# Two transformer layers: product-key expert FFN, then sorted top-one mixture of experts

A Trainium2 kernel in raw Bass, and a series of changes to it. Each change is traced through the code, then its result is given.

The kernel runs 16 batches of 256 tokens through two layers in raw engine streams ordered by explicit semaphores. Layer 1's attention for batch `i - 1` is interleaved with layer 0 for batch `i` in one `body(i, j)` each on tensor, scalar and vector, and `xall` holds the residual for all 32 token tiles. After the batches, the vector engine computes sorted destinations, `pool` scatters `xn1all` rows into `xsorted`, and 39 sorted tiles pass through the expert FFN in 13 rounds of three. In that phase sync loads `xs`, tensor transposes and multiplies, scalar applies Gelu and stores `ys` to `ysorted`, and vector copies weights and adds the bias. Each ring slot has its own DMA semaphore, and `f_xT_ps`, `f_xT`, `f_w1`, `f_h_ps`, `f_h`, `f_y_ps` and `f_y` order the engines tile by tile before the gather and final add.

## The inputs

The reference program's inputs, by name, type and shape:

~~~text
L0_attn_hidden_states: float32 [16, 256, 128]
L0_attn_Wq: float32 [128, 128]
L0_attn_bq: float32 [128]
L0_attn_Wk: float32 [128, 128]
L0_attn_bk: float32 [128]
L0_attn_Wv: float32 [128, 128]
L0_attn_bv: float32 [128]
L0_ffn_w_q: float32 [2048, 128]
L0_ffn_keys: float32 [8, 32, 2, 128]
L0_ffn_expert_down: float32 [1024, 128]
L0_ffn_expert_up: float32 [1024, 128]
L0_ffn_norm_w: float32 [128]
L1_attn_wq: float32 [128, 128]
L1_attn_wk: float32 [128, 128]
L1_attn_wv: float32 [128, 128]
L1_attn_wo: float32 [128, 128]
L1_ffn_gate_w: float32 [128, 8]
L1_ffn_w1: float32 [8, 128, 512]
L1_ffn_b1: float32 [8, 512]
L1_ffn_w2: float32 [8, 512, 128]
L1_ffn_b2: float32 [8, 128]
~~~

## The kernel

This version passes the check below. Parts that the changes do not touch are left out, as marked.

~~~python
from contextlib import ExitStack
import concourse.bass as bass
from concourse import mybir
F32 = mybir.dt.float32
BF16 = mybir.dt.bfloat16
I32 = mybir.dt.int32
U32 = mybir.dt.uint32
ALU = mybir.AluOpType
ACT = mybir.ActivationFunctionType
AX_X = mybir.AxisListType.X
P = 128
D = 128
B, S = 16, 256
TB = S // P
NT = B * TB
LAND = 64
PH, NKEYS, TOPK = 8, 32, 8
NEXP = NKEYS * NKEYS
EC = NEXP // P
NH, HD = 16, 8
NE, FF = 8, 512
FC = FF // P
ST = NT + NE - 1
SLOTS = 6
HB = 64
QPART = (0, 1, 2, 0, 0, 1)
KPART = (0, 1, 0, 2, 1, 0)
UNITS = TB * PH
RING = 3
ZC = 256
C_IDENT, C_POOL, C_MASKQ, C_MASKK, C_TRI = 0, 128, 256, 384, 512
C_COS, C_SIN = 640, 896
C_IOTA8, C_IOTAST = 1152, 1160
C_SEL = C_IOTAST + ST
C_ALL = C_SEL + NH * P
C_STAY = C_SEL
def shape_constants(np):
# ... lines 38 to 47 left out
    for t in range(TB):
        for base, tab in ((C_COS, np.cos(ang)), (C_SIN, np.sin(ang))):
            rows = np.tile(tab[t * P:(t + 1) * P], (1, 2 * NH)).astype(np.float32)
            rows[:, :NH * HD // 2] *= np.float32(1.0 / np.sqrt(np.float32(HD)))
            c[:, base + P * t:base + P * (t + 1)] = rows
    c[:, C_IOTA8:C_IOTA8 + NE] = np.arange(NE)
    c[:, C_IOTAST:C_IOTAST + ST] = np.arange(ST)
    for h in range(NH):
        for half in (0, HB):
            c[half + 3 * h:half + 3 * h + 3, C_SEL + P * h:C_SEL + P * (h + 1)] = 1.0
    return c
class Marks:
    def __init__(self, eng, sem, base):
        self.eng, self.sem, self.base, self.n = eng, sem, base, 0
    def did(self, ins):
        ins.then_inc(self.sem, 1)
        self.n += 1
        return self.n
    def need(self, n):
        self.eng.wait_ge(self.sem, self.base + n)
def bc(ap, axis, n):
    ap = ap.unsqueeze(axis)
    return ap.broadcast_to([n if k == axis else s for k, s in enumerate(ap.shape)])
def build(nc, x, Wq, bq, Wk, bk, Wv, bv, w_q, keys, e_down, e_up, norm_w, wq1, wk1, wv1, wo1,
          gate_w, w1, b1, w2, b2, consts, out):
    with ExitStack() as ctx:
        def sb(name, shape, dt=F32):
            return ctx.enter_context(nc.sbuf_tensor(name, shape, dt))
        def sem(name):
            return ctx.enter_context(nc.semaphore(name))
        bank = [ctx.enter_context(nc.psum_tensor(f"bank{k}", [P, 512], F32)) for k in range(8)]
# ... lines 79 to 99 left out
        b2_sb = sb("b2_sb", [P, NE * D])
        xall = sb("xall", [P, NT * D])
        xn1all = sb("xn1all", [P, NT * D])
        onehot = sb("onehot", [P, NT * NE])
        esum = sb("esum", [P, NT])
        st = sb("st", [P, TB, 6])
        mv = sb("mv", [P, TB, 2])
# ... lines 107 to 152 left out
        QT = sb("QT", [P, NH // 2, TB * P], BF16)
        KT = sb("KT", [P, NH // 2, TB * P], BF16)
        smax = sb("smax", [P, TB, NH])
        srest = sb("srest", [P, TB, NH])
        nmp = sb("nmp", [P, TB, 2, HB], BF16)
        nm = nmp[:, :, 0, 0:3 * NH].rearrange("p t (h r) -> p t h r", r=3)
        nmT = sb("nmT", [P, TB * P], BF16)
        pT = sb("pT", [P, 3, 384])
        orec = sb("orec", [P, TB, NH])
        o_sb = sb("o_sb", [P, TB, D])
        oT = sb("oT", [P, TB * P])
        rank = sb("rank", [P, NT * NE])
        tot = sb("tot", [P, NT * NE])
        incl = sb("incl", [P, NE, NT])
        ntile_i = sb("ntile_i", [P, NE], I32)
        ntile = sb("ntile", [P, NE])
        nincl = sb("nincl", [P, NE])
        dest = sb("dest", [P, NT])
        dest_u = sb("dest_u", [P, NT], U32)
        tcmp = sb("tcmp", [P, ST, NE])
        tile_e = sb("tile_e", [P, ST])
        tile_ei = sb("tile_ei", [P, ST], I32)
        xs = sb("xs", [P, RING, D])
        xsT = sb("xsT", [P, RING, P])
        hT = hid[:, 0:RING, :].rearrange("p k (c q) -> p k c q", q=P)
        w1e = m[:, :, 0:FF]
        ys = hc[:, 0, 0:RING * D].rearrange("p (k d) -> p k d", d=D)
        yg = sb("yg", [P, 4, D])
        fin = pair[:, 0].rearrange("p (a b) c -> p a (b c)", a=4)
        zero = sb("zero", [P, ZC])
        tick = sb("tick", [P, 1])
        xsorted = nc.dram_tensor("xsorted", [ST * P, D], F32, kind="Internal").ap()
        ysorted = nc.dram_tensor("ysorted", [ST * P, D], F32, kind="Internal").ap()
        S_ = {n: sem(n) for n in (
            "loaded_consts", "loaded_x", "loaded_setup", "loaded_w", "pe_setup", "act_setup", "dve_setup",
            "v_setup",
            "l0_v", "l0_norm", "l0_xrT_ps", "l0_xrT", "l0_qkv_ps", "l0_sim_ps", "l0_z", "l0_zmax",
            "l0_exp", "l0_sims", "l0_kv", "l0_kl_ps", "l0_kl", "l0_g_ps", "l0_g", "l0_m_ps", "l0_m",
            "l0_att_ps", "l0_att", "l0_mask", "l0_coef", "l0_down_ps", "l0_hid", "l0_cT_ps", "l0_hc",
            "l0_up_ps", "l0_x1", "l0_xn1", "l0_xn1T_ps", "l0_xn1T", "l0_kept",
            "l1_v", "l1_qkv_ps", "l1_qkv", "l1_lgneg", "l1_lgsum", "l1_part", "l1_rest", "l1_low",
            "l1_split", "l1_T_ps", "l1_T", "l1_s_ps", "l1_max", "l1_nm", "l1_nmT_ps", "l1_nmT", "l1_p_ps", "l1_p",
            "l1_pv", "l1_o", "l1_oT_ps", "l1_oT", "l1_wo_ps", "l1_x2",
            "r_v", "zeroed", "r_rank_ps", "r_dest", "r_te", "scattered", "f_x", "f_xT_ps", "f_w1", "f_xT", "f_h_ps",
            "f_h", "f_y_ps", "f_y", "f_stored", "gathered", "final", "out_stored")}
        s = type("Semaphores", (), S_)
        tile_loaded = [sem(f"tile_loaded{k}") for k in range(RING)]
        tile_stored = [sem(f"tile_stored{k}") for k in range(RING)]
        gathered = [sem(f"gathered{k}") for k in range(4)]
        out_stored = [sem(f"out_stored{k}") for k in range(4)]
        def since(e, which, i, per, n):
            if isinstance(i, int) and i * per + n - per <= 0:
                return
            e.wait_ge(which, i * per + (n - per))
        def apart(e):
            e.wait_ge(s.dve_setup, 1)
        N_L0V, N_L1V = 71, 23
        block = ctx.enter_context(nc.Block())
        @block.sync
        def _(sp):
            sp.dma_start(cst[:], consts[:, 0:C_STAY]).then_inc(s.loaded_consts, 16)
            sp.dma_start(sel_rows, consts[:, C_SEL:C_ALL]).then_inc(s.loaded_consts, 16)
            xv = x.rearrange("b (t p) d -> p (b t) d", p=P)
            xs_ = xall[:].rearrange("p (n d) -> p n d", d=D)
            for q in range(4):
                sp.dma_start(xs_[:, q * 8:(q + 1) * 8, :], xv[:, q * 8:(q + 1) * 8, :]).then_inc(s.loaded_x, 16)
            for k, (w, b) in enumerate(((Wq, bq), (Wk, bk), (Wv, bv))):
                sp.dma_start(wqkv0[:, k * D:(k + 1) * D], w).then_inc(s.loaded_setup, 16)
                sp.dma_start(bqkv0[:, k * D:(k + 1) * D], b.rearrange("(o d) -> o d", o=1).broadcast_to([P, D])).then_inc(s.loaded_setup, 16)
            for k, w in enumerate((wq1, wk1, wv1)):
                sp.dma_start(wqkvg1[:, k * D:(k + 1) * D], w).then_inc(s.loaded_setup, 16)
            sp.dma_start(wqkvg1[:, 3 * D:], gate_w).then_inc(s.loaded_setup, 16)
            sp.dma_start(wo_sb[:], wo1).then_inc(s.loaded_setup, 16)
            sp.wait_ge(s.scattered, 16 * NT)
            for k in range(RING):
                sp.dma_start(xs[:, k, :], xsorted[k * P:(k + 1) * P, :]).then_inc(tile_loaded[k], 16)
            with sp.Fori(1, ST // RING) as r:
                for k in range(RING):
                    since(sp, s.f_xT_ps, r, RING, k + 1)
                    sp.dma_start(xs[:, k, :], xsorted[bass.ds(r * (RING * P) + k * P, P), :]).then_inc(tile_loaded[k], 16)
        @block.gpsimd
        def _(pool):
            pool.dma_start(key_rows, keys.rearrange("h k s d -> (h k s) d").rearrange("(c p) d -> p c d", p=P)).then_inc(s.loaded_w, 16)
            pool.dma_start(wqp, w_q.rearrange("(c p) d -> p c d", p=P)).then_inc(s.loaded_w, 16)
            pool.dma_start(down_rows, e_down.rearrange("(c p) d -> p c d", p=P)).then_inc(s.loaded_w, 16)
            pool.dma_start(up[:], e_up.rearrange("(c p) d -> p c d", p=P)).then_inc(s.loaded_w, 16)
            pool.dma_start(nw[:], norm_w.rearrange("(d o) -> d o", o=1)).then_inc(s.loaded_w, 16)
            pool.dma_start(b1_rows[:], b1.rearrange("e (c p) -> (e c) p", p=P)).then_inc(s.loaded_w, 16)
            pool.dma_start(w1_sb[:].rearrange("p (e f) -> p e f", e=NE), w1.rearrange("e d f -> d e f")).then_inc(s.loaded_w, 16)
            pool.dma_start(w2_sb[:].rearrange("p (e d) -> p e d", d=D), w2.rearrange("e (c p) d -> p (e c) d", p=P)).then_inc(s.loaded_w, 16)
            pool.dma_start(b2_sb[:], b2.rearrange("(o e) d -> o (e d)", o=1).broadcast_to([P, NE * D])).then_inc(s.loaded_w, 16)
            pool.wait_ge(s.dve_setup, 1)
            xz = xsorted.rearrange("(p r) d -> p (r d)", p=P)
            done = 0
            while done < ST * D:
                n = min(ZC, ST * D - done)
                pool.dma_start(xz[:, done:done + n], zero[:, 0:n]).then_inc(s.zeroed, 16)
                done += n
            def layer0(i):
                for u in range(UNITS):
                    t, h = u // PH, u % PH
                    if h == 0:
                        continue
                    pool.wait_ge(s.l0_mask, i * UNITS + (u + 1))
                    k = t * (PH - 1) + h
                    if h > 1:
                        pool.wait_ge(s.l0_coef, i * (UNITS - TB) + (k - 1))
                    pool.tensor_tensor(coef[:, t, :], coef[:, t, :], m[:, u % RING, :], ALU.add).then_inc(s.l0_coef, 1)
            layer0(0)
            with pool.Fori(1, B) as i:
                layer0(i)
            pool.wait_ge(s.zeroed, 16 * -(-ST * D // ZC))
            pool.wait_ge(s.r_dest, 1)
            for n in range(NT):
                pool.indirect_dma_start(xsorted, bass.IndirectOffsetOnAxis(ap=dest_u[:, n:n + 1], axis=0),
                                        xn1all[:, n * D:(n + 1) * D], None).then_inc(s.scattered, 16)
            for k in range(RING):
                pool.wait_ge(tile_stored[k], 16 * (ST // RING))
            for n in range(NT):
                if n >= 4:
                    pool.wait_ge(s.final, n - 3)
                pool.indirect_dma_start(yg[:, n % 4, :], None, ysorted,
                                        bass.IndirectOffsetOnAxis(ap=dest_u[:, n:n + 1], axis=0)).then_inc(gathered[n % 4], 16)
        @block.tensor
        def _(pe):
            mm = pe.matmul
            pe.wait_ge(s.loaded_consts, 32)
            pe.wait_ge(s.loaded_w, 16 * 9)
            for c in range(4):
                ins = pe.transpose(bank[0][:, c * P:(c + 1) * P], key_rows[:, c, :], ident)
            ins.then_inc(s.pe_setup, 1)
            for c in range(EC):
                ins = pe.transpose(bank[1 + c // 4][:, (c % 4) * P:(c % 4 + 1) * P], down_rows[:, c, :], ident)
            ins.then_inc(s.pe_setup, 1)
            pe.transpose(bank[3][:, 0:NE * FC], b1_rows[:], ident[0:NE * FC, 0:NE * FC]).then_inc(s.pe_setup, 1)
            pe.wait_ge(s.act_setup, 1)
            kT = keysT[:].rearrange("p (h k s) -> p h s k", h=PH, s=2)
            for c in range(2 * PH):
                ins = mm(bank[4][:, c * NKEYS:(c + 1) * NKEYS], wqp[:, c, :], kT[:, c // 2, c % 2, :],
                         start=True, stop=True)
# ... lines 293 to 296 left out
            def l1_front(j):
                pe.wait_ge(s.l0_xn1T, j + 1)
                since(pe, s.l1_x2, j, 1, 1)
                for t in range(TB):
                    mm(bank[7 - t][:, 0:3 * D + NE], xn1T[:, t * P:(t + 1) * P], wqkvg1[:], start=True,
                       stop=True).then_inc(s.l1_qkv_ps, 1)
            def l1_turn(j):
                pe.wait_ge(s.l1_split, j * 4 + 4)
                pe.wait_ge(s.l1_qkv, j * 2 + 2)
                for n, (t, w) in enumerate(((0, 0), (0, 1), (1, 0), (1, 1))):
                    b = bank[4 + n][:].bitcast(BF16)
                    for c in range(NH // 2):
                        src = split[:, t, w, 2 * c:2 * c + 2, :].rearrange("p h c -> p (h c)")
                        ins = pe.transpose(b[:, c * P:(c + 1) * P], src, ident_b[:])
                    ins.then_inc(s.l1_T_ps, 1)
            def head(ap, h):
                return ap[HB * (h % 2):HB * (h % 2) + SLOTS * HD, h // 2, :]
            def l1_score(j, h):
                if h == 0:
                    pe.wait_ge(s.l1_T, j * 4 + 4)
                if h >= RING:
                    pe.wait_ge(s.l1_max, j * NH + (h - RING + 1))
                b, q, k = bank[4 + h % RING], head(QT, h), head(KT, h)
                mm(b[:, 128:384], ident_b[:], mask_q[:], start=True, stop=False, skip_group_check=True)
                mm(b[:, 0:256], q[:, P:2 * P], k, start=False, stop=False, skip_group_check=True)
                mm(b[:, 256:384], q[:, 0:P], k[:, 0:P], start=False, stop=True,
                   skip_group_check=True).then_inc(s.l1_s_ps, 1)
            def l1_turn_max(j):
                pe.wait_ge(s.l1_nm, j + 1)
                b = bank[7][:].bitcast(BF16)
                for t in range(TB):
                    ins = pe.transpose(b[:, t * P:(t + 1) * P], nmp[:, t].rearrange("p c r -> p (c r)"), ident_b[:])
                ins.then_inc(s.l1_nmT_ps, 1)
            def l1_prob(j, h):
# ... lines 331 to 345 left out
            def l1_values(j, h):
                pe.wait_ge(s.l1_p, j * NH + (h + 1))
                o = bank[7][:, 0:TB * NH * (HD + 1)].rearrange("p (t h d) -> p t h d", t=TB, h=NH)
                p = pT[:, h % RING, :]
                mm(o[:, 0, h, :], p[:, 0:P], vaug[:, 0, h, :], start=(h == 0), stop=False, skip_group_check=True)
                mm(o[:, 1, h, :], p[:, P:2 * P], vaug[:, 0, h, :], start=False, stop=False, skip_group_check=True)
                mm(o[:, 1, h, :], p[:, 2 * P:3 * P], vaug[:, 1, h, :], start=False, stop=(h == NH - 1),
                   skip_group_check=True).then_inc(s.l1_pv, 1)
            def l1_out(j):
                pe.wait_ge(s.l1_o, j + 1)
                for t in range(TB):
                    ins = pe.transpose(bank[7][:, t * P:(t + 1) * P], o_sb[:, t, :], ident)
                ins.then_inc(s.l1_oT_ps, 1)
                pe.wait_ge(s.l1_oT, j + 1)
                for t in range(TB):
                    ins = mm(bank[6][:, t * P:(t + 1) * P], oT[:, t * P:(t + 1) * P], wo_sb[:], start=True, stop=True)
                ins.then_inc(s.l1_wo_ps, 1)
            def l0_front(i):
                pe.wait_ge(s.l0_norm, i + 1)
                since(pe, s.l0_xn1T, i, 1, 1)
                for w in range(2):
                    for t in range(TB):
                        ins = pe.transpose(bank[0][:, (w * TB + t) * P:(w * TB + t + 1) * P], xr[:, w, t, :], ident)
                ins.then_inc(s.l0_xrT_ps, 1)
                pe.wait_ge(s.l0_xrT, i + 1)
                since(pe, s.l0_x1, i, 1, 1)
                for t in range(TB):
                    mm(bank[1 + t][:, 0:3 * D], xrT[:, t * P:(t + 1) * P], wqkv0[:], start=True,
# ... lines 374 to 394 left out
            def l0_down(i):
                for c in range(EC // 2):
                    if c:
                        pe.wait_ge(s.l0_hid, i * 4 + c)
                    for a in range(2):
                        e = 2 * c + a
                        ins = mm(bank[1][:, a * 256:(a + 1) * 256], downT[:, e * P:(e + 1) * P], xrT[:, 256:512],
                                 start=True, stop=True)
                    ins.then_inc(s.l0_down_ps, 1)
            def l0_up(i):
                pe.wait_ge(s.l0_coef, i * (UNITS - TB) + (UNITS - TB))
                pe.wait_ge(s.l0_hid, i * 4 + 4)
                for c in range(EC // 2 + 1):
                    if c < EC // 2:
                        if c >= 2:
                            pe.wait_ge(s.l0_hc, i * 4 + (c - 1))
                        for a in range(2):
                            for t in range(TB):
                                e = 2 * c + a
                                ins = pe.transpose(bank[1 + c % 2][:, (a * TB + t) * P:(a * TB + t + 1) * P],
                                                   coef[:, t, e * P:(e + 1) * P], ident)
                        ins.then_inc(s.l0_cT_ps, 1)
                    if c >= 1:
                        pe.wait_ge(s.l0_hc, i * 4 + c)
                        for a in range(2):
                            for t in range(TB):
                                e = 2 * (c - 1) + a
                                ins = mm(bank[3][:, t * P:(t + 1) * P],
                                         hc[:, (c - 1) % 2, (a * TB + t) * P:(a * TB + t + 1) * P], up[:, e, :],
                                         start=(e == 0 and t == 0), stop=(e == EC - 1), skip_group_check=True)
                        ins.then_inc(s.l0_up_ps, 1)
                pe.wait_ge(s.l0_xn1, i + 1)
                for t in range(TB):
                    ins = pe.transpose(bank[0][:, t * P:(t + 1) * P], xn1[:, t, :], ident)
                ins.then_inc(s.l0_xn1T_ps, 1)
            def body(i, j):
                if j is not None:
                    l1_front(j)
                if i is not None:
                    l0_front(i)
                if j is not None:
                    l1_turn(j)
                if i is not None:
                    l0_attention(i)
                    l0_down(i)
                if j is not None:
                    for h in range(NH):
                        l1_score(j, h)
                    l1_turn_max(j)
                    for h in range(NH + 1):
                        if h < NH:
                            l1_prob(j, h)
                        if h:
                            l1_values(j, h - 1)
                    l1_out(j)
                if i is not None:
                    l0_up(i)
            body(0, None)
            with pe.Fori(1, B) as i:
                body(i, i - 1)
            body(None, B - 1)
            pe.wait_ge(s.l1_x2, B)
            mm(bank[0][:, 0:NT * NE], cst[:, C_TRI:C_TRI + P], onehot[:], start=True, stop=True)
            mm(bank[1][:, 0:NT * NE], ones[:], onehot[:], start=True, stop=True).then_inc(s.r_rank_ps, 1)
            pe.wait_ge(s.r_te, 1)
            with pe.Fori(0, ST // RING) as r:
                for k in range(RING):
                    n = r * RING + k
                    e = pe.value_load(tile_ei[0:1, bass.ds(n, 1)], min_val=0, max_val=NE - 1)
                    pe.wait_ge(tile_loaded[k], r * 16 + 16)
                    pe.transpose(bank[2][:, k * P:(k + 1) * P], xs[:, k, :], ident).then_inc(s.f_xT_ps, 1)
                    pe.wait_ge(s.f_xT, n + 1)
                    pe.wait_ge(s.f_w1, n + 1)
                    for c in range(FC):
                        ins = mm(bank[3 + k][:, c * P:(c + 1) * P], w1e[:, k, c * P:(c + 1) * P],
                                 xsT[:, k, :], start=True, stop=True)
                    ins.then_inc(s.f_h_ps, 1)
                    pe.wait_ge(s.f_h, n * FC + FC)
                    pe.wait_ge(s.f_y, n)
                    for c in range(FC):
                        ins = mm(bank[6][:, 0:D], hT[:, k, c, :], w2_sb[:, bass.ds(e * (FC * D) + c * D, D)],
                                 start=(c == 0), stop=(c == FC - 1))
                    ins.then_inc(s.f_y_ps, 1)
        @block.scalar
        def _(act):
            def copy(o, i_):
                return act.activation(o, i_, ACT.Copy)
            act.wait_ge(s.pe_setup, 1)
            copy(keysT[:], bank[0][:]).then_inc(s.act_setup, 1)
            act.wait_ge(s.pe_setup, 2)
            for c in range(2):
                act.activation(downT[:, c * 512:(c + 1) * 512], bank[1 + c][:], ACT.Copy, scale=nw[:, 0:1]).then_inc(s.act_setup, 1)
            act.wait_ge(s.pe_setup, 3)
            copy(b1_sb[:], bank[3][:, 0:NE * FC]).then_inc(s.act_setup, 1)
            act.wait_ge(s.pe_setup, 4)
            act.activation(fold[:], bank[4][:], ACT.Copy, scale=nw[:, 0:1]).then_inc(s.act_setup, 1)
            def l0_front(i):
                act.wait_ge(s.l0_xrT_ps, i + 1)
                copy(xrT[:], bank[0][:]).then_inc(s.l0_xrT, 1)
                for t in range(TB):
                    act.wait_ge(s.l0_sim_ps, i * TB + (t + 1))
                    copy(sims[:, t].rearrange("p g k -> p (g k)"), bank[3 - 3 * t][:]).then_inc(s.l0_sims, 1)
            def l0_exp(i):
                act.wait_ge(s.l0_zmax, i + 1)
                for t in range(TB):
                    for w in range(2):
                        act.activation(ez[:, t, w, :], z[:, t, w, :], ACT.Exp, bias=zmax[:, t, w:w + 1],
                                       accum_out=zsum[:, t, w:w + 1]).then_inc(s.l0_exp, 1)
            def l0_attention(i):
                act.wait_ge(s.l0_kl_ps, i + 1)
                copy(klS[:], bank[1][0:LAND, 0:D]).then_inc(s.l0_kl, 1)
                copy(hS[:], bank[1][:, D:2 * D]).then_inc(s.l0_kl, 1)
                copy(eqT[:], bank[2][:, 0:TB * P]).then_inc(s.l0_kl, 1)
                act.wait_ge(s.l0_g_ps, i + 1)
                copy(gS[:], bank[2][:, 0:D]).then_inc(s.l0_g, 1)
                act.wait_ge(s.l0_m_ps, i + 1)
                copy(mS[:], bank[1][:, 0:D]).then_inc(s.l0_m, 1)
            def l0_down(i):
                for c in range(EC // 2):
                    act.wait_ge(s.l0_down_ps, i * 4 + (c + 1))
                    act.activation(hid[:, c, :], bank[1][:], ACT.Gelu).then_inc(s.l0_hid, 1)
            def l0_end(i):
                act.wait_ge(s.l0_xn1T_ps, i + 1)
                copy(xn1T[:], bank[0][:, 0:TB * P]).then_inc(s.l0_xn1T, 1)
                copy(xn1all[:, bass.ds(i * (TB * D), TB * D)], xn1[:].rearrange("p t d -> p (t d)")).then_inc(s.l0_kept, 1)
            def l1_split(j):
                for t in range(TB):
# ... lines 522 to 528 left out
                def extra(src, w, part, ins=None):
                    for t in range(TB):
                        v = src[:].rearrange("p (t w h) d -> p t w h d", t=TB, w=2)[:, t, w] if src is rest else \
                            src[:, t, w, :].rearrange("p (h d) -> p h d", d=HD)
                        for n, which in enumerate((QPART, KPART)[w]):
                            if which == part and n != part:
                                ins = copy(split[:, t, w, :, n * HD:(n + 1) * HD], v)
                    return ins
# ... lines 537 to 542 left out
            def l1_turn(j):
                for n, (t, w) in enumerate(((0, 0), (0, 1), (1, 0), (1, 1))):
                    act.wait_ge(s.l1_T_ps, j * 4 + (n + 1))
                    copy((QT, KT)[w][:, :, t * P:(t + 1) * P],
                         bank[4 + n][:].bitcast(BF16).rearrange("p (c q) -> p c q", q=P)).then_inc(s.l1_T, 1)
            def l1_prob(j):
                act.wait_ge(s.l1_nmT_ps, j + 1)
                copy(nmT[:], bank[7][:].bitcast(BF16)[:, 0:TB * P]).then_inc(s.l1_nmT, 1)
                for h in range(NH):
                    act.wait_ge(s.l1_p_ps, j * NH + (h + 1))
                    if h >= RING:
                        act.wait_ge(s.l1_pv, j * NH + (h - RING + 1))
                    act.activation(pT[:, h % RING, :], bank[4 + h % RING][:, 0:384], ACT.Exp).then_inc(s.l1_p, 1)
            def l1_out(j):
                act.wait_ge(s.l1_oT_ps, j + 1)
                copy(oT[:], bank[7][:, 0:TB * P]).then_inc(s.l1_oT, 1)
            def body(i, j):
                if i is not None:
                    l0_front(i)
                if j is not None:
                    l1_split(j)
                if i is not None:
                    l0_exp(i)
                if j is not None:
                    l1_turn(j)
                if i is not None:
                    l0_attention(i)
                    l0_down(i)
                if j is not None:
                    l1_prob(j)
                    l1_out(j)
                if i is not None:
                    l0_end(i)
            body(0, None)
            with act.Fori(1, B) as i:
                body(i, i - 1)
            body(None, B - 1)
            act.wait_ge(s.r_te, 1)
            with act.Fori(0, ST // RING) as r:
                for k in range(RING):
                    n = r * RING + k
                    e = act.value_load(tile_ei[0:1, bass.ds(n, 1)], min_val=0, max_val=NE - 1)
                    act.wait_ge(s.f_h_ps, n + 1)
                    for c in range(FC):
                        act.activation(hT[:, k, c, :], bank[3 + k][:, c * P:(c + 1) * P], ACT.Gelu,
                                       bias=b1_sb[:, bass.ds(e * FC + c, 1)]).then_inc(s.f_h, 1)
                    act.wait_ge(s.f_y, n + 1)
                    act.dma_start(ysorted[bass.ds(n * P, P), :], ys[:, k, :]).then_inc(tile_stored[k], 16)
            for q in range(NT // 4):
                act.wait_ge(s.final, q * 4 + 4)
                for k in range(4):
                    n = q * 4 + k
                    act.dma_start(out.rearrange("b (t p) d -> (b t) p d", p=P)[n], fin[:, k, :]).then_inc(out_stored[k], 16)
            for k in range(4):
                act.wait_ge(out_stored[k], 16 * (NT // 4))
        @block.vector
        def _(v):
            tt, ts, stt, cp = v.tensor_tensor, v.tensor_scalar, v.scalar_tensor_tensor, v.tensor_copy
            v.memset(ones[:], 1.0)
            v.memset(vaug[:], 1.0)
            v.memset(split[:], 0.0)
            v.memset(nmp[:], 0.0)
            v.wait_ge(s.loaded_consts, 32)
            for a in range(2):
                cp(mask_q[:, a, :], cst[:, C_MASKQ:C_MASKQ + P])
                cp(mask_k[:, a, :], cst[:, C_MASKK:C_MASKK + P])
            cp(sel_b[:], sel_rows)
            cp(ident_b[:], ident)
            v.memset(zero[:], 0.0).then_inc(s.dve_setup, 1)
            v.wait_ge(s.dve_setup, 1)
            v.wait_ge(s.loaded_x, 64)
            v.wait_ge(s.loaded_setup, 16 * 11)
            def carry_wait():
                v.memset(tick[:], 0.0)
            def norm_stats(c, i, kinds):
                for t in range(TB):
                    a = c.did(v.bn_stats(st[:, t, :], xall[:, bass.ds(i * (TB * D) + t * D, D)]))
                c.need(a)
                carry_wait()
# ... lines 622 to 636 left out
            def l0_front(i, c):
                norm_stats(c, i, 2)
                for w in range(2):
                    for t in range(TB):
                        ins = ts(xr[:, w, t, :], xall[:, bass.ds(i * (TB * D) + t * D, D)], mv[:, t, 0:1],
                                 sc[:, w, t:t + 1], ALU.subtract, ALU.mult)
                ins.then_inc(s.l0_norm, 1)
            def l0_softmax(i, c):
# ... lines 645 to 648 left out
                for t in range(TB):
                    a = c.did(v.reduce_max(zmax[:, t, :], z[:, t, 0:2, :], axis=AX_X))
                c.need(a)
                ts(zmax[:], zmax[:], -1.0, None, ALU.mult).then_inc(s.l0_zmax, 1)
# ... lines 653 to 678 left out
            def l0_attention(i, c):
                v.wait_ge(s.l0_att_ps, i + 1)
                for t in range(TB):
                    xt = xall[:, bass.ds(i * (TB * D) + t * D, D)]
                    a = c.did(stt(xt, bank[2][:, t * P:(t + 1) * P], zrec[:, t, 0:1], xt, ALU.mult, ALU.add))
                return a
            def l0_unit(i, c, u):
# ... lines 686 to 690 left out
                if h == 0:
                    dst = coef[:, t, :]
                    since(v, s.l0_cT_ps, i, 4, 4)
                else:
                    dst = m[:, u % RING, :]
                    last = [w for w in range(u) if w % PH and w % RING == u % RING]
                    if last:
                        w = last[-1]
                        v.wait_ge(s.l0_coef, i * (UNITS - TB) + ((w // PH) * (PH - 1) + w % PH))
                    else:
                        since(v, s.l0_coef, i, UNITS - TB, UNITS - TB)
                stt(dst, gu, tau[:, u:u + 1], gu, ALU.is_ge, ALU.mult).then_inc(s.l0_mask, 1)
            def l0_up(i, c):
                for k in range(EC // 2):
                    v.wait_ge(s.l0_cT_ps, i * 4 + (k + 1))
                    if k >= 2:
                        v.wait_ge(s.l0_up_ps, i * 4 + (k - 1))
                    tt(hc[:, k % 2, :], bank[1 + k % 2][:], hid[:, k, :], ALU.mult).then_inc(s.l0_hc, 1)
                v.wait_ge(s.l0_up_ps, i * 4 + 4)
                xt = xall[:, bass.ds(i * (TB * D), TB * D)]
                tt(xt, xt, bank[3][:, 0:TB * P], ALU.add).then_inc(s.l0_x1, 1)
                apart(v)
                v.wait_ge(s.l0_x1, i + 1)
                norm_stats(c, i, 1)
                since(v, s.l0_kept, i, 1, 1)
                for t in range(TB):
                    ins = ts(xn1[:, t, :], xall[:, bass.ds(i * (TB * D) + t * D, D)], mv[:, t, 0:1],
                             sc[:, 0, t:t + 1], ALU.subtract, ALU.mult)
                ins.then_inc(s.l0_xn1, 1)
            def l1_front(j, c):
# ... lines 721 to 746 left out
                for t in range(TB):
                    a = c.did(ts(onehot[:, bass.ds(j * (TB * NE) + t * NE, NE)], cst[:, C_IOTA8:C_IOTA8 + NE],
                             lgf[:, t:t + 1], None, ALU.is_equal))
                v.wait_ge(s.l1_part, j * 2 + 1)
# ... lines 751 to 760 left out
                v.wait_ge(s.l1_lgsum, j * 2 + 2)
                c.did(cp(esum[:, bass.ds(j * TB, TB)], lgs[:]))
            def l1_max(j, h):
                v.wait_ge(s.l1_s_ps, j * NH + (h + 1))
                b = bank[4 + h % RING]
                v.reduce_max(smax[:, 1, h:h + 1], b[:, 0:256], axis=AX_X)
                v.reduce_max(smax[:, 0, h:h + 1], b[:, 256:384], axis=AX_X).then_inc(s.l1_max, 1)
            def l1_nm(j, c):
                v.wait_ge(s.l1_max, j * NH + NH)
                c.need(c.did(ts(nm[:, :, :, 0], smax[:], -1.0, None, ALU.mult)))
                c.need(c.did(stt(srest[:], smax[:], -1.0, nm[:, :, :, 0], ALU.mult, ALU.subtract)))
                c.need(c.did(cp(nm[:, :, :, 1], srest[:])))
                c.need(c.did(tt(nm[:, :, :, 2], srest[:], nm[:, :, :, 1], ALU.subtract)))
                cp(nmp[:, :, 1, :], nmp[:, :, 0, :]).then_inc(s.l1_nm, 1)
            def l1_norm(j, c):
                v.wait_ge(s.l1_pv, j * NH + NH)
                o = bank[7][:, 0:TB * NH * (HD + 1)].rearrange("p (t h d) -> p t h d", t=TB, h=NH)
                c.need(c.did(v.reciprocal(orec[:], o[:, :, :, HD])))
                for t in range(TB):
                    ins = tt(o_sb[:, t].rearrange("p (h d) -> p h d", d=HD), o[:, t, :, 0:HD],
                             bc(orec[:, t], 2, HD), ALU.mult)
                ins.then_inc(s.l1_o, 1)
            def l1_out(j, c):
                v.wait_ge(s.l1_wo_ps, j + 1)
                xt = xall[:, bass.ds(j * (TB * D), TB * D)]
                tt(xt, xt, bank[6][:, 0:TB * P], ALU.add).then_inc(s.l1_x2, 1)
            def body(i, j):
                c0 = Marks(v, s.l0_v, i * N_L0V) if i is not None else None
                c1 = Marks(v, s.l1_v, j * N_L1V) if j is not None else None
                if i is not None:
                    l0_front(i, c0)
                if j is not None:
                    l1_front(j, c1)
                if i is not None:
                    l0_softmax(i, c0)
                    l0_topk(i, c0)
                for u in range(UNITS):
                    if i is not None:
                        l0_unit(i, c0, u)
                        if u == 2:
                            done = l0_attention(i, c0)
                    if j is not None:
                        if u < 8:
                            l1_max(j, 2 * u)
                            l1_max(j, 2 * u + 1)
                        if u == 7:
                            l1_nm(j, c1)
                if j is not None:
                    l1_norm(j, c1)
                    l1_out(j, c1)
                if i is not None:
                    c0.need(done)
                    l0_up(i, c0)
                print("marks", c0 and c0.n, c1 and c1.n)
                assert i is None or c0.n == N_L0V
                assert j is None or c1.n == N_L1V
            body(0, None)
            with v.Fori(1, B) as i:
                body(i, i - 1)
            body(None, B - 1)
            c = Marks(v, s.r_v, 0)
            v.wait_ge(s.r_rank_ps, 1)
            cp(rank[:], bank[0][:, 0:NT * NE])
            c.need(c.did(cp(tot[:], bank[1][:, 0:NT * NE])))
            tv = tot[:].rearrange("p (n e) -> p e n", e=NE)
            for e in range(NE):
                a = c.did(v.tensor_tensor_scan(incl[:, e, :], ones[:, 0:NT], tv[:, e, :], 0.0, ALU.mult, ALU.add))
            c.need(a)
            c.need(c.did(ts(ntile_i[:], incl[:, :, NT - 1], float(P - 1), None, ALU.add)))
            c.need(c.did(v.tensor_single_scalar(ntile_i[:], ntile_i[:], 7, ALU.arith_shift_right)))
            c.need(c.did(cp(ntile[:], ntile_i[:])))
# ... lines 832 to 835 left out
            c.need(c.did(tt(tv, tv, incl[:], ALU.add)))
            c.need(c.did(stt(rv, bc(ntile[:], 1, NT), float(P), tot[:].rearrange("p (n e) -> p n e", e=NE),
                             ALU.mult, ALU.add)))
            c.need(c.did(tt(rank[:], rank[:], onehot[:], ALU.mult)))
            c.need(c.did(v.reduce_sum(dest[:], rv, axis=AX_X)))
            cp(dest_u[:], dest[:]).then_inc(s.r_dest, 1)
            c.need(c.did(tt(tcmp[:], bc(cst[:, C_IOTAST:C_IOTAST + ST], 2, NE), bc(nincl[:], 1, ST), ALU.is_ge)))
            c.need(c.did(v.reduce_sum(tile_e[:], tcmp[:], axis=AX_X)))
            ts(tile_ei[:], tile_e[:], float(NE - 1), None, ALU.min).then_inc(s.r_te, 1)
            v.wait_ge(s.r_te, 1)
            c.need(c.did(v.reciprocal(esum[:], esum[:])))
            def sorted_tiles(r):
                for k in range(RING):
                    n = r * RING + k
                    e = v.value_load(tile_ei[0:1, bass.ds(n, 1)], min_val=0, max_val=NE - 1)
                    cp(w1e[:, k, :], w1_sb[:, bass.ds(e * FF, FF)]).then_inc(s.f_w1, 1)
                    v.wait_ge(s.f_xT_ps, n + 1)
                    cp(xsT[:, k, :], bank[2][:, k * P:(k + 1) * P]).then_inc(s.f_xT, 1)
                    v.wait_ge(s.f_y_ps, n + 1)
                    since(v, tile_stored[k], r, 16, 16)
                    tt(ys[:, k, :], bank[6][:, 0:D], b2_sb[:, bass.ds(e * D, D)], ALU.add).then_inc(s.f_y, 1)
            sorted_tiles(0)
            with v.Fori(1, ST // RING) as r:
                sorted_tiles(r)
            for n in range(NT):
                v.wait_ge(gathered[n % 4], 16 * (n // 4 + 1))
                if n >= 4:
                    v.wait_ge(out_stored[n % 4], 16 * (n // 4))
                stt(fin[:, n % 4, :], yg[:, n % 4, :], esum[:, n:n + 1], xall[:, n * D:(n + 1) * D],
                    ALU.mult, ALU.add).then_inc(s.final, 1)
_INS = ["L0_attn_hidden_states", "L0_attn_Wq", "L0_attn_bq", "L0_attn_Wk", "L0_attn_bk", "L0_attn_Wv", "L0_attn_bv",
        "L0_ffn_w_q", "L0_ffn_keys", "L0_ffn_expert_down", "L0_ffn_expert_up", "L0_ffn_norm_w",
        "L1_attn_wq", "L1_attn_wk", "L1_attn_wv", "L1_attn_wo", "L1_ffn_gate_w", "L1_ffn_w1", "L1_ffn_b1",
        "L1_ffn_w2", "L1_ffn_b2"]
def kernel(**inputs):
    import numpy as np
    import concourse.bacc as bacc
    from concourse.bass_utils import run_bass_kernel_spmd
    nc = bacc.Bacc("TRN2", target_bir_lowering=False, num_devices=1)
    arrays = {f"in_{name}": np.ascontiguousarray(inputs[name]) for name in _INS}
    arrays["in_shape_constants"] = shape_constants(np)
    args = [nc.dram_tensor(n, a.shape, mybir.dt.from_np(a.dtype), kind="ExternalInput").ap() for n, a in arrays.items()]
    out = nc.dram_tensor("out_dram", (B, S, D), F32, kind="ExternalOutput").ap()
    build(nc, *args, out)
    r = run_bass_kernel_spmd(nc, [arrays], core_ids=[0])
    return r.results[0]["out_dram"]
~~~

## The check

Each version is built for the chip and then run in the instruction-level simulator with its race detector on. The run must end, and the outputs must be finite and agree with the reference within bounds. A version can fail by a data race (a PSUM bank conflict among them), a semaphore race, a deadlock, NaN or inf, wrong values, a read of memory that it has not written, or a refusal by the build. The simulator fills memory that was never written with NaN and refuses most reads of bytes that still belong to an earlier tile.

## Change 1, to the kernel above

~~~diff
--- before.py
+++ after.py
@@ -196,10 +196,6 @@
             "r_v", "zeroed", "r_rank_ps", "r_dest", "r_te", "scattered", "f_x", "f_xT_ps", "f_w1", "f_xT", "f_h_ps",
             "f_h", "f_y_ps", "f_y", "f_stored", "gathered", "final", "out_stored")}
         s = type("Semaphores", (), S_)
-        tile_loaded = [sem(f"tile_loaded{k}") for k in range(RING)]
-        tile_stored = [sem(f"tile_stored{k}") for k in range(RING)]
-        gathered = [sem(f"gathered{k}") for k in range(4)]
-        out_stored = [sem(f"out_stored{k}") for k in range(4)]
         def since(e, which, i, per, n):
             if isinstance(i, int) and i * per + n - per <= 0:
                 return
@@ -225,11 +221,11 @@
             sp.dma_start(wo_sb[:], wo1).then_inc(s.loaded_setup, 16)
             sp.wait_ge(s.scattered, 16 * NT)
             for k in range(RING):
-                sp.dma_start(xs[:, k, :], xsorted[k * P:(k + 1) * P, :]).then_inc(tile_loaded[k], 16)
+                sp.dma_start(xs[:, k, :], xsorted[k * P:(k + 1) * P, :]).then_inc(s.f_x, 16)
             with sp.Fori(1, ST // RING) as r:
                 for k in range(RING):
                     since(sp, s.f_xT_ps, r, RING, k + 1)
-                    sp.dma_start(xs[:, k, :], xsorted[bass.ds(r * (RING * P) + k * P, P), :]).then_inc(tile_loaded[k], 16)
+                    sp.dma_start(xs[:, k, :], xsorted[bass.ds(r * (RING * P) + k * P, P), :]).then_inc(s.f_x, 16)
         @block.gpsimd
         def _(pool):
             pool.dma_start(key_rows, keys.rearrange("h k s d -> (h k s) d").rearrange("(c p) d -> p c d", p=P)).then_inc(s.loaded_w, 16)
@@ -266,13 +262,12 @@
             for n in range(NT):
                 pool.indirect_dma_start(xsorted, bass.IndirectOffsetOnAxis(ap=dest_u[:, n:n + 1], axis=0),
                                         xn1all[:, n * D:(n + 1) * D], None).then_inc(s.scattered, 16)
-            for k in range(RING):
-                pool.wait_ge(tile_stored[k], 16 * (ST // RING))
+            pool.wait_ge(s.f_stored, 16 * ST)
             for n in range(NT):
                 if n >= 4:
                     pool.wait_ge(s.final, n - 3)
                 pool.indirect_dma_start(yg[:, n % 4, :], None, ysorted,
-                                        bass.IndirectOffsetOnAxis(ap=dest_u[:, n:n + 1], axis=0)).then_inc(gathered[n % 4], 16)
+                                        bass.IndirectOffsetOnAxis(ap=dest_u[:, n:n + 1], axis=0)).then_inc(s.gathered, 16)
         @block.tensor
         def _(pe):
             mm = pe.matmul
@@ -461,7 +456,7 @@
                 for k in range(RING):
                     n = r * RING + k
                     e = pe.value_load(tile_ei[0:1, bass.ds(n, 1)], min_val=0, max_val=NE - 1)
-                    pe.wait_ge(tile_loaded[k], r * 16 + 16)
+                    pe.wait_ge(s.f_x, n * 16 + 16)
                     pe.transpose(bank[2][:, k * P:(k + 1) * P], xs[:, k, :], ident).then_inc(s.f_xT_ps, 1)
                     pe.wait_ge(s.f_xT, n + 1)
                     pe.wait_ge(s.f_w1, n + 1)
@@ -587,14 +582,13 @@
                         act.activation(hT[:, k, c, :], bank[3 + k][:, c * P:(c + 1) * P], ACT.Gelu,
                                        bias=b1_sb[:, bass.ds(e * FC + c, 1)]).then_inc(s.f_h, 1)
                     act.wait_ge(s.f_y, n + 1)
-                    act.dma_start(ysorted[bass.ds(n * P, P), :], ys[:, k, :]).then_inc(tile_stored[k], 16)
+                    act.dma_start(ysorted[bass.ds(n * P, P), :], ys[:, k, :]).then_inc(s.f_stored, 16)
             for q in range(NT // 4):
                 act.wait_ge(s.final, q * 4 + 4)
                 for k in range(4):
                     n = q * 4 + k
-                    act.dma_start(out.rearrange("b (t p) d -> (b t) p d", p=P)[n], fin[:, k, :]).then_inc(out_stored[k], 16)
-            for k in range(4):
-                act.wait_ge(out_stored[k], 16 * (NT // 4))
+                    act.dma_start(out.rearrange("b (t p) d -> (b t) p d", p=P)[n], fin[:, k, :]).then_inc(s.out_stored, 16)
+            act.wait_ge(s.out_stored, 16 * NT)
         @block.vector
         def _(v):
             tt, ts, stt, cp = v.tensor_tensor, v.tensor_scalar, v.scalar_tensor_tensor, v.tensor_copy
@@ -852,15 +846,15 @@
                     v.wait_ge(s.f_xT_ps, n + 1)
                     cp(xsT[:, k, :], bank[2][:, k * P:(k + 1) * P]).then_inc(s.f_xT, 1)
                     v.wait_ge(s.f_y_ps, n + 1)
-                    since(v, tile_stored[k], r, 16, 16)
+                    since(v, s.f_stored, r, RING * 16, (k + 1) * 16)
                     tt(ys[:, k, :], bank[6][:, 0:D], b2_sb[:, bass.ds(e * D, D)], ALU.add).then_inc(s.f_y, 1)
             sorted_tiles(0)
             with v.Fori(1, ST // RING) as r:
                 sorted_tiles(r)
             for n in range(NT):
-                v.wait_ge(gathered[n % 4], 16 * (n // 4 + 1))
+                v.wait_ge(s.gathered, 16 * (n + 1))
                 if n >= 4:
-                    v.wait_ge(out_stored[n % 4], 16 * (n // 4))
+                    v.wait_ge(s.out_stored, 16 * (n - 3))
                 stt(fin[:, n % 4, :], yg[:, n % 4, :], esum[:, n:n + 1], xall[:, n * D:(n + 1) * D],
                     ALU.mult, ALU.add).then_inc(s.final, 1)
 _INS = ["L0_attn_hidden_states", "L0_attn_Wq", "L0_attn_bq", "L0_attn_Wk", "L0_attn_bk", "L0_attn_Wv", "L0_attn_bv",
~~~

The change replaces the per-slot semaphores `tile_loaded`, `tile_stored`, `gathered` and `out_stored` with one counting semaphore per stream. Two things are to be checked: whether `f_x` reaching `n * 16 + 16` proves that tile `n` is in `xs` while later loads are in flight, and whether the `f_stored`, `gathered` and `out_stored` thresholds prove the same for the transfers they guard.

Sync issues three loads back to back, into `xs[:, 0, :]`, `xs[:, 1, :]` and `xs[:, 2, :]`, each adding 16 to `f_x`, with no wait between them. The tensor engine's wait for tile 0 is `n * 16 + 16`, 16. The Trainium skill's "DMA: Bandwidth & Descriptors" says that each engine a DMA uses, 16 of them for a 128-partition tile, posts its own +1 and that a shared count does not tell which transfer has landed. Five engines done with all three loads give 15, a sixth done with tile 0 gives 16, and ten engines, at eight partitions each, still owe 80 partitions of tile 0. The wait passes and the transpose reads them, so the threshold proves nothing about tile 0.

The other streams have the same shape. Three `f_stored` stores can be in flight when `v` asks for 16 at tile 3. Four gathers are issued before any `final` wait, and four output stores follow each `act.wait_ge(s.final, q * 4 + 4)`. The waits for whole totals, `16 * ST` and `16 * NT`, are exact. The `f_x` wait comes first, since no tile is stored or gathered before tile 0 is transposed.

Verdict: it fails with a semaphore race.

Result: the version failed with a semaphore race.

~~~text
SemaphoreRace: PE (I-1339) waits for semaphore $169 f_x >= 16, which can be met by SP (I-70) (incremented it to 16) and also by SP (I-72) (incremented it to 48): on hardware the wait may pass after either.
~~~

## Change 2, to the kernel above

~~~diff
--- before.py
+++ after.py
@@ -457,7 +457,7 @@
             mm(bank[0][:, 0:NT * NE], cst[:, C_TRI:C_TRI + P], onehot[:], start=True, stop=True)
             mm(bank[1][:, 0:NT * NE], ones[:], onehot[:], start=True, stop=True).then_inc(s.r_rank_ps, 1)
             pe.wait_ge(s.r_te, 1)
-            with pe.Fori(0, ST // RING) as r:
+            def sorted_tiles(r):
                 for k in range(RING):
                     n = r * RING + k
                     e = pe.value_load(tile_ei[0:1, bass.ds(n, 1)], min_val=0, max_val=NE - 1)
@@ -470,11 +470,15 @@
                                  xsT[:, k, :], start=True, stop=True)
                     ins.then_inc(s.f_h_ps, 1)
                     pe.wait_ge(s.f_h, n * FC + FC)
-                    pe.wait_ge(s.f_y, n)
+                    if not isinstance(n, int) or n:
+                        pe.wait_ge(s.f_y, n)
                     for c in range(FC):
                         ins = mm(bank[6][:, 0:D], hT[:, k, c, :], w2_sb[:, bass.ds(e * (FC * D) + c * D, D)],
                                  start=(c == 0), stop=(c == FC - 1))
                     ins.then_inc(s.f_y_ps, 1)
+            sorted_tiles(0)
+            with pe.Fori(1, ST // RING) as r:
+                sorted_tiles(r)
         @block.scalar
         def _(act):
             def copy(o, i_):
@@ -811,7 +815,6 @@
                 if i is not None:
                     c0.need(done)
                     l0_up(i, c0)
-                print("marks", c0 and c0.n, c1 and c1.n)
                 assert i is None or c0.n == N_L0V
                 assert j is None or c1.n == N_L1V
             body(0, None)
~~~

The change runs the tensor engine's first `sorted_tiles` round outside the loop with a Python integer `r`, skips the `f_y` wait when `n` is integer zero, and deletes a print. Two things are to be checked: whether `bank[6]` is free for tile zero without an `f_y` wait, and whether the peeled round and `Fori(1, ST // RING)` together keep every index and semaphore threshold per tile.

In the peeled call `r` is 0, so `n` is the integer 0, 1 or 2, and only `n` = 0 skips `pe.wait_ge(s.f_y, n)`. A wait for zero holds nothing back. The last use of `bank[6]` before tile 0 is `l1_out`, whose product `v` reads in `tt(xt, xt, bank[6][:, 0:TB * P], ALU.add)`, which adds one to `l1_x2`. The tensor engine passed `pe.wait_ge(s.l1_x2, B)` with all 16 increments before the rank matmuls, so the bank is free. Tiles 1 and 2 wait for `f_y` of 1 and 2.

The peeled round covers tiles 0 to 2. `pe.Fori(1, ST // RING)` runs `r` = 1 to 12, tiles 3 to 38, so 39 tiles run once each and in order. The body derives every threshold from `r` and `n`: `tile_loaded[k]` needs 16 in round 0 and 208 in round 12, `f_h` needs 4 at tile 0 and 156 at tile 38, and `f_xT` and `f_w1` need `n + 1`. The producers on scalar, vector and sync still add the same counts per tile, and `f_xT_ps`, `f_h_ps` and `f_y_ps` still rise by one per tile.

Verdict: it passes the check.

Result: the version passed the check.

## Change 3, to the kernel above

~~~diff
--- before.py
+++ after.py
@@ -587,21 +587,19 @@
                         act.activation(hT[:, k, c, :], bank[3 + k][:, c * P:(c + 1) * P], ACT.Gelu,
                                        bias=b1_sb[:, bass.ds(e * FC + c, 1)]).then_inc(s.f_h, 1)
                     act.wait_ge(s.f_y, n + 1)
-                    act.dma_start(ysorted[bass.ds(n * P, P), :], ys[:, k, :]).then_inc(tile_stored[k], 16)
+                    act.dma_start(ysorted[bass.ds(n * P, P), :], ys[:, k, :]).then_inc(s.f_stored, 16)
             for q in range(NT // 4):
                 act.wait_ge(s.final, q * 4 + 4)
                 for k in range(4):
                     n = q * 4 + k
-                    act.dma_start(out.rearrange("b (t p) d -> (b t) p d", p=P)[n], fin[:, k, :]).then_inc(out_stored[k], 16)
-            for k in range(4):
-                act.wait_ge(out_stored[k], 16 * (NT // 4))
+                    act.dma_start(out.rearrange("b (t p) d -> (b t) p d", p=P)[n], fin[:, k, :]).then_inc(s.out_stored, 16)
+            act.wait_ge(s.out_stored, 16 * NT)
         @block.vector
         def _(v):
             tt, ts, stt, cp = v.tensor_tensor, v.tensor_scalar, v.scalar_tensor_tensor, v.tensor_copy
             v.memset(ones[:], 1.0)
             v.memset(vaug[:], 1.0)
             v.memset(split[:], 0.0)
-            v.memset(nmp[:], 0.0)
             v.wait_ge(s.loaded_consts, 32)
             for a in range(2):
                 cp(mask_q[:, a, :], cst[:, C_MASKQ:C_MASKQ + P])
~~~

The change moves the scalar queue's `ysorted` and output stores onto the single semaphores `f_stored` and `out_stored`, and removes the vector engine's memset of `nmp`. Two things are to be checked: whether every `tile_stored[k]` and `out_stored[k]` count that `pool` and `v` await is still reached, and whether every column of `nmp` that `l1_turn_max` transposes is written beforehand.

Scalar's stores now add to `s.f_stored` and `s.out_stored`, while `since(v, tile_stored[k], r, 16, 16)`, the `pool` wait for 208 and `v.wait_ge(out_stored[n % 4], 16 * (n // 4))` still read the lists. No printed line adds to those lists any more, so `v` would stop for good at tile 3, asking `tile_stored[0]` for 16. That is a real fault, but it lies in the sorted phase, after all 16 batches.

`nmp` is `[P, TB, 2, HB]` with `HB` = 64, and `nm` is its half 0, columns `0:3 * NH`, which is 48. `l1_nm` writes `nm[:, :, :, 0]`, `nm[:, :, :, 1]` and `nm[:, :, :, 2]`: 16 heads times three, columns 0 to 47. Columns 48 to 63 of half 0 had no printed writer but the deleted `v.memset(nmp[:], 0.0)`. The last line, `cp(nmp[:, :, 1, :], nmp[:, :, 0, :])`, reads all 64 columns for both `t`.

So this copy, even before the transpose in `l1_turn_max`, reads 16 unwritten columns per `t`. It runs for `j` = 0 inside `body(1, 0)`, long before the first sorted tile, and is met first.

Verdict: it reads memory that it has not written, or goes out of bounds.

Result: the version read memory that it had not written, or went out of bounds.

~~~text
RuntimeError: Attempt to read data for sbuf tensor nmp (id: 78) accessed memory that's partially uninitialized
~~~
